# A change to a kernel

A Trainium2 kernel in raw Bass. Each change is traced through the code before it is run; then its result is given, and at the end why.

## The inputs

The reference program's inputs, by name, type and shape:

~~~text
x: float32 [32, 512, 512]
ctx_1024: float32 [32, 512, 512]
L0_xattn_q_norm_g: float32 [512]
L0_xattn_q_norm_b: float32 [512]
L0_xattn_kv_norm_g: float32 [512]
L0_xattn_kv_norm_b: float32 [512]
L0_xattn_Wq: float32 [512, 512]
L0_xattn_Wk: float32 [512, 512]
L0_xattn_Wv: float32 [512, 512]
L0_xattn_Wo: float32 [512, 512]
L0_xattn_bo: float32 [512]
~~~

## The kernel

This version passes the check below. Parts that the changes do not touch are left out, as marked.

~~~python
from contextlib import ExitStack
import concourse.bass as bass
from concourse import mybir
ALU = mybir.AluOpType
ACT = mybir.ActivationFunctionType
AX_X = mybir.AxisListType.X
AX_XY = mybir.AxisListType.XY
F32 = mybir.dt.float32
F32R = mybir.dt.float32r
P = 128
D = 512
NC = D // P
HEADS = 16
DH = D // HEADS
NZ = D // DH
HU = P // DH
NU = HEADS // HU
KROWS = 3 * DH
SROW = KROWS
SHIFTS = P - SROW
SCALE = float(DH) ** -0.5
# ... lines 22 to 24 left out
CHUNKS = len(TERMS) * NC // PARTS
NGEN = 3
NSCORE = 4
# ... lines 28 to 65 stand in the diff
    orders = [order.split() for order in ORDER[engine]]
    early = sum(int(t.partition("*")[2] or 1) for t in orders[NU - 1] if t.partition("*")[0] == "v")
    steps, of_batch = [], {"v": early}
    for s, order in enumerate(orders):
# ... lines 70 to 72 left out
        for token in order:
            kind, _, times = token.partition("*")
            for _i in range(int(times or 1)):
                count = of_batch if kind in OVER_BATCH else of_step
# ... lines 77 to 86 left out
PLAN_OF_ALL = {engine: items(engine) for engine in ORDER}
PLAN = PLAN_OF_ALL
# ... lines 89 to 94 left out
def first_of(plan, engine, s):
    return next(kind for kind, n, part in plan[engine][s] if kind in ("q", "k"))
for _n in range(2 * NC):
    _s = next(_i for _i in range(NU) if ("x", _n, 0) in PLAN["pe"][_i])
    _at = PLAN["pe"][_s].index(("x", _n, 0))
    assert _s > 1 or _s == 1 and _at > PLAN["pe"][1].index(("q" if _n < NC else "k", 0, PARTS - 1))
    for _i in range(_s, NU - 1):
        for _j, (_kind, _v, _part) in enumerate(PLAN["pe"][_i]):
            assert _n < NC or _kind != "v" or _i == _s and _j < _at
AFTER_ST = []
for _s in range(NU):
    _last = PLAN["pe"][_s].index(("st", NC - 1, HU - 1))
    AFTER_ST.append(next(_n for _kind, _n, _part in PLAN["pe"][_s][_last:] if _kind == "pv"))
SCORES = [[(_kind, HU * _n + _part) for _kind, _n, _part in PLAN["pe"][_s] if _kind in ("st", "s")] for _s in range(NU)]
SCORE_AT = {(_s, *_item): _i for _s in range(NU) for _i, _item in enumerate(SCORES[_s])}
PER_STEP = 2 * NC * HU
GEN = []
GEN_AT = {}
for _s in range(NU):
    for _kind, _n, _part in PLAN["pe"][_s]:
# ... lines 115 to 124 stand in the diff
def build(nc, x, ctx_in, q_g, q_b, kv_g, kv_b, wq, wk, wv, wo, bo, out):
    B = x.shape[0]
    with ExitStack() as es:
        def sb(name, shape, dt=F32):
            return es.enter_context(nc.sbuf_tensor(name, shape, dt))
        def ps(name):
            return es.enter_context(nc.psum_tensor(name, [P, D], F32))
        def sem(name):
            return es.enter_context(nc.semaphore(name))
        w_hl = {n: sb(f"w_{n}", [P, 2, NC, D], F32R) for n in "qkvo"}
        q_stack = sb("q_stack", [P, 2, HU, D], F32R)
        k_stack = sb("k_stack", [P, 2, HU, D], F32R)
        q_nat = sb("q_nat", [P, 2, D], F32R)
        k_nat = sb("k_nat", [P, 2, D], F32R)
# ... lines 139 to 158 stand in the diff
        moments = sb("moments", [P, 8, 2])
        neg_shift = sb("neg_shift", [P, 8])
        var_eps = sb("var_eps", [P, 8])
# ... lines 162 to 172 stand in the diff
        gen = [ps(f"gen{i}") for i in range(NGEN)]
        full = {k: sem(f"{k}_in_psum") for k in "vomzxqk"}
        free = {k: sem(f"{k}_out_of_psum") for k in "vomzxqk"}
        st_full = sem("st_full")
        s_full = sem("s_full")
        exp_done = sem("exp_done")
        max_done = sem("max_done")
        pv_done = sem("pv_done")
# ... lines 181 to 187 left out
        stack_used = sem("stack_used")
        q_stacked = sem("q_stacked")
        k_stacked = sem("k_stacked")
        pool_added = sem("pool_added")
        ctx_read = sem("ctx_read")
        ctx_hi = sem("ctx_hi")
        ctx_split = sem("ctx_split")
# ... lines 195 to 197 left out
        tile_loaded = [sem(f"tile_loaded{i}") for i in range(8)]
        ln_stats = sem("ln_stats")
        ln_aggr = sem("ln_aggr")
        ln_var = sem("ln_var")
# ... lines 202 to 207 stand in the diff
        w_loaded = {n: sem(f"w_{n}_loaded") for n in "qkvo"}
        cols_loaded = sem("cols_loaded")
        bias_mm = sem("bias_mm")
        bias_row = sem("bias_row")
        bias_turned = sem("bias_turned")
        bias_cols = sem("bias_cols")
# ... lines 214 to 216 left out
        bo_mm = sem("bo_mm")
# ... lines 218 to 228 left out
        def raw(ap):
            return ap.bitcast(F32)
        def valid(b):
            return not known(b) or 0 <= b < B
        def wait(eng, s, value):
            assert known(value) or value.min_val > 0
            if not known(value) or value > 0:
                eng.wait_ge(s, value)
        def last(b):
            return known(b) and b == B - 1
# ... lines 239 to 246 left out
        def gen_at(kind, n):
            return gen[GEN_AT[(kind, n)] % NGEN]
        def gen_bank(eng, b, kind, n):
            back = bank_before(GEN_AT[(kind, n)], len(GEN), NGEN)
            while back > -3 * len(GEN):
                kind2, off, n2, per = GEN[back % len(GEN)]
                b2 = b + off + back // len(GEN)
                if valid(b2):
                    wait(eng, free[kind2], b2 * per + n2 + 1)
                    break
                back = bank_before(back, len(GEN), NGEN)
            return gen_at(kind, n)
        def score_at(s, kind, i):
            return score[(PER_STEP * s + SCORE_AT[(s, kind, i)]) % NSCORE]
        def score_bank(eng, b, s, kind, i):
            back = bank_before(PER_STEP * s + SCORE_AT[(s, kind, i)], PER_STEP * NU, NSCORE)
            while back > -2 * PER_STEP * NU:
                b2, s2 = b + back // (PER_STEP * NU), back % (PER_STEP * NU) // PER_STEP
                kind2, i2 = SCORES[s2][back % PER_STEP]
# ... lines 266 to 281 left out
        def all_batches(eng, batch):
            batch(-1)
            batch(0)
            with eng.Fori(1, B - 1) as b:
                batch(b)
            batch(B - 1)
            batch(B)
        block = es.enter_context(nc.Block())
        @block.sync
        def _(sp):
            def prepare(b, s):
                if (b, s) == (-1, 1):
# ... lines 294 to 306 stand in the diff
                sp.dma_start(res[:, i % 2, :], x_v[NC * b + i]).then_inc(res_loaded[i % 2], 16)
            def batch(b):
                PLAN = plan_of(b)
                for s in range(NU):
                    if known(b):
                        prepare(b, s)
                    b1, u1 = unit(b, s, 1)
                    b2, u2 = unit(b, s, 2)
                    for kind, n, part in PLAN["sp"][s]:
                        if kind == "load" and valid(b + 1):
# ... lines 317 to 327 left out
                        if kind == "first_res" and valid(b):
                            load_residual(b, n)
                            if last(b):
                                load_residual(b, n + 2)
                        if kind == "store" and valid(b - 1):
                            wait(sp, act_out_free, 4 * (b - 1) + n + 2)
                            src = tok[:, n, :] if last(b - 1) else res[:, n % 2, :]
                            sp.dma_start(out_v[NC * (b - 1) + n], src).then_inc(stored[n % 2], 16)
            all_batches(sp, batch)
            for i in range(2):
                sp.wait_ge(stored[i], 16 * 2 * B)
        @block.gpsimd
# ... lines 340 to 357 stand in the diff
                    pool.wait_ge(cols_ready, 1)
                    pool.wait_ge(w_loaded["q"], 16)
                    for c in range(NC):
                        pool.tensor_scalar(by_dim("q", scaled("q", c)), by_head("q", probs[:, 0, c, :]),
                                           norm_cols[:, 0, c:c + 1], None, ALU.mult).then_inc(q_scaled, 1)
            def add(t, n):
# ... lines 364 to 374 stand in the diff
                    if known(b):
                        prepare(b, s)
                    bp, up = unit(b, s, -1)
                    for kind, n, part in PLAN["pool"][s]:
                        if kind == "add" and valid(b) and not (last(b) and s == NU - 1):
                            add(NU * b + s, n)
                        if kind == "ln" and valid(b + 1):
# ... lines 382 to 388 stand in the diff
                                               ALU.mult).then_inc(ln_shift, 1)
                        if kind == "res_add" and valid(b - 1) and not last(b - 1):
                            wait(pool, free["o"], 4 * (b - 1) + n + 1)
                            wait(pool, res_loaded[n % 2], 16 * (2 * (b - 1) + n // 2 + 1))
                            pool.tensor_tensor(res[:, n % 2], res[:, n % 2], act_out[:], ALU.add).then_inc(act_out_free, 1)
                        if kind == "split" and valid(bp):
                            wait(pool, ctx_hi, NU * bp + up + 1)
                            pool.tensor_tensor(ctx_hl[:, 1, up], ctx_n[:], raw(ctx_hl[:, 0, up]),
                                               ALU.subtract).then_inc(ctx_split, 1)
            all_batches(pool, batch)
# ... lines 399 to 405 stand in the diff
                act.wait_ge(w_loaded[name], 16)
                for c in range(NC):
                    if name in "qk":
                        act.wait_ge(q_scaled if name == "q" else k_scaled, c + 1)
                        act.activation(w_hl[name][:, 0, c, :], scaled(name, c), ACT.Identity).then_inc(w_hi, 1)
                    else:
                        act.activation(w_hl[name][:, 0, c, :], probs[:, n, c, :], ACT.Identity,
                                       scale=1.0 if gain is None else norm_cols[:, gain, c:c + 1]).then_inc(w_hi, 1)
            def prepare(b, s):
# ... lines 415 to 421 stand in the diff
                    high_weights(0, "q", 0)
                    high_weights(1, "k", 2)
                    act.wait_ge(bias_cols, 1)
# ... lines 425 to 428 left out
            def batch(b):
                PLAN = plan_of(b)
                for s in range(NU):
                    t = NU * b + s
                    b1, u1 = unit(b, s, 1)
                    b2, u2 = unit(b, s, 2)
                    bp, up = unit(b, s, -1)
                    for kind, n, part in PLAN["act"][s]:
# ... lines 437 to 452 stand in the diff
                        bv = b + (s == NU - 1)
                        if kind == "v" and valid(bv):
                            wait(act, full["v"], 4 * bv + n + 1)
                            wait(act, pv_done, 16 * (bv - 1) + 12 + n + 1)
                            act.activation(v_sb[:, n, :], gen_at("v", n)[:], ACT.Identity).then_inc(free["v"], 1)
                        if kind == "gelu" and valid(b - 1):
                            wait(act, o_biased, 4 * (b - 1) + n + 1)
                            if not last(b - 1):
                                wait(act, act_out_free, 4 * (b - 1) + n + 1)
# ... lines 462 to 468 stand in the diff
                        if kind == "x" and valid(b + 1):
                            wait(act, full["x"], 8 * (b + 1) + n + 1)
                            act.activation(xt["x" if n < NC else "c"][:, 0, :, P * (n % NC):P * (n % NC + 1)],
                                           gen_at("x", n)[:].rearrange("p (c n) -> p c n", c=NC),
                                           ACT.Identity).then_inc(x_hi, 1)
                        if kind == "q" and valid(b2):
                            wait(act, full["q"], NU * b2 + u2 + 1)
                            wait(act, q_stacked, 48 * (NU * b2 + u2))
                            act.activation(q_nat[:, 0, :], gen_at("q", u2)[:], ACT.Identity,
                                           bias=bias_q[:, u2:u2 + 1]).then_inc(q_hi, 1)
                            if known(b) and (b, s) == (-1, 2):
                                act.wait_ge(q_hi, 1)
                                act.wait_ge(stack_used, 1)
                                restack(act, u2, q_nat, q_stack, ((0, 0), (1, 0)), q_stacked)
                                act.wait_ge(free["q"], 1)
                                act.dma_start(raw(q_stack[2 * DH:3 * DH, u2 % 2, :, :]),
                                              raw(q_nat[:, 1, :])).then_inc(q_stacked, 16)
                        if kind == "k" and valid(b2):
                            wait(act, full["k"], NU * b2 + u2 + 1)
                            wait(act, k_stacked, 48 * (NU * b2 + u2))
                            act.activation(k_nat[:, 0, :], gen_at("k", u2)[:], ACT.Identity,
                                           bias=bias_k[:, u2:u2 + 1]).then_inc(k_hi, 1)
                        if kind == "mh" and valid(b1):
                            wait(act, full["m"], NU * b1 + u1 + 1)
                            wait(act, free["m"], NU * b1 + u1)
                            act.activation(max_cut[SROW:P, :], gen_at("m", u1)[SROW:P, 0:P], ACT.Identity,
                                           scale=cut_sign[SROW:P, 0:1]).then_inc(max_cut_done, 1)
# ... lines 496 to 502 stand in the diff
        def _(dve):
            dve.memset(maxes[:], 0.0)
            dve.memset(z_inv[:], 1.0).then_inc(stack_used, 2)
            dve.wait_ge(consts, 8)
            dve.tensor_reduce(chunk_mask[:], ident[:].rearrange("p (g c) -> p c g", c=NC), AX_X,
                              ALU.add).then_inc(mask_made, 1)
            dve.tensor_reduce(head_mask[:], ident[:].rearrange("p (g h c) -> p h g c", h=HU, c=NC), AX_XY,
                              ALU.add).then_inc(mask_made, 1)
            dve.wait_ge(cols_mm, 1)
            dve.tensor_copy(norm_cols[:], score[3][:, 0:4 * NC].rearrange("p (n c) -> p n c", c=NC)).then_inc(cols_ready, 1)
            def low_weights(n, name, gain):
                for c in range(NC):
# ... lines 515 to 520 left out
                    else:
                        dve.scalar_tensor_tensor(out=dst, in0=probs[:, n, c, :], scalar=norm_cols[:, gain, c:c + 1], in1=high,
                                                 op0=ALU.mult, op1=ALU.subtract).then_inc(w_ready, 1)
            def turned_row(n, name):
                dve.wait_ge(bias_mm, n + 1)
                for u in range(NU):
                    cols = slice(P * u, P * (u + 1))
                    mm = dve.tensor_copy(res[0:1, n, cols].rearrange("p (d j) -> p j d", j=HU),
                                         score[n][0:1, cols].rearrange("p (j d) -> p j d", d=DH))
                mm.then_inc(bias_row, 1)
            def prepare(b, s):
                if (b, s) == (-1, 2):
                    turned_row(0, "q")
                    turned_row(1, "k")
# ... lines 535 to 542 stand in the diff
                        dve.tensor_copy(k_stack[SROW:P, slot, :, :],
# ... lines 544 to 550 stand in the diff
                    dve.tensor_copy(bias_all[:], ctx_ps[:]).then_inc(bo_ready, 1)
                    low_weights(3, "o", None)
                    dve.wait_ge(bo_ready, 1)
            def low_part(dst, psum, hi, done, bias=None):
                if bias is None:
                    dve.tensor_tensor(dst, psum, raw(hi), ALU.subtract).then_inc(done, 1)
                else:
                    dve.scalar_tensor_tensor(out=dst, in0=psum, scalar=bias, in1=raw(hi), op0=ALU.add,
                                             op1=ALU.subtract).then_inc(done, 1)
            def batch(b):
                PLAN = plan_of(b)
                for s in range(NU):
                    b1, u1 = unit(b, s, 1)
                    b2, u2 = unit(b, s, 2)
                    bp, up = unit(b, s, -1)
                    t1, t2, tp = NU * b1 + u1, NU * b2 + u2, NU * bp + up
                    for kind, n, part in PLAN["dve"][s]:
                        if kind in ("q", "k") and known(b) and kind == first_of(PLAN, "dve", s):
                            prepare(b, s)
                        if kind == "s" and valid(b1):
                            i = NC * n + part
                            if i == 0:
                                wait(dve, full["m"], t1 - 1)
                            wait(dve, s_full, 16 * t1 + i + 1)
                            dve.tensor_reduce(maxes[:, u1 % 2, SROW + i:SROW + i + 1], score_at(s, "s", i)[:], AX_X, ALU.max,
                                              negate=True).then_inc(max_done, 1)
# ... lines 577 to 597 stand in the diff
                            wait(dve, ln_shift, k - 7)
                            dve.memset(spare[:, n:n + 1], 0.0)
                            dve.bn_aggr(moments[:, n, :], stats[:, n, :]).then_inc(ln_aggr, 1)
                        if kind == "lv" and valid(b + 1):
# ... lines 602 to 604 left out
                            dve.tensor_scalar(var_eps[:, n:n + 1], moments[:, n, 1:2], EPS, None, ALU.add)
                            dve.tensor_scalar(neg_mean[:, n:n + 1], moments[:, n, 0:1], -1.0, None,
                                              ALU.mult).then_inc(ln_var, 1)
                        if kind == "x" and valid(b + 1):
                            src = xt["x" if n < NC else "c"]
# ... lines 610 to 623 left out
                        if kind == "q" and valid(b2):
                            wait(dve, q_hi, t2 + 1)
                            low_part(q_nat[:, 1, :], gen_at("q", u2)[:], q_nat[:, 0, :], free["q"],
                                     bias_q[:, u2:u2 + 1])
                        if kind == "k" and valid(b2):
                            wait(dve, k_hi, t2 + 1)
                            low_part(k_nat[:, 1, :], gen_at("k", u2)[:], k_nat[:, 0, :], free["k"],
                                     bias_k[:, u2:u2 + 1])
                        if kind == "md" and valid(b1):
                            wait(dve, max_done, 16 * (t1 + 1))
                            dve.tensor_reduce(maxes[:, u1 % 2, SROW + SHIFTS // 2:P],
                                              maxes[:, u1 % 2, SROW:SROW + SHIFTS // 2].unsqueeze(2), AX_X,
                                              ALU.max).then_inc(max_copied, 1)
# ... lines 637 to 643 stand in the diff
        @block.tensor
# ... lines 645 to 651 stand in the diff
                    pe.wait_ge(w_loaded[name], 16)
                mm = pe.matmul(score[n][0:1, :], norm_cols[:, shift, c:c + 1], probs[:, n, c, :], start=(c == 0),
                               stop=(c == NC - 1))
                if c == NC - 1:
                    mm.then_inc(bias_mm, 1)
            def prepare(kind, b, s):
                if (kind, b, s) == ("q", -1, 2):
# ... lines 659 to 661 left out
                    for n in range(2):
                        for u in range(NU):
                            mm = pe.matmul(score[2][:, NU * n + u:NU * n + u + 1], res[0:1, n, P * u:P * (u + 1)],
# ... lines 665 to 669 left out
                if (kind, b, s) == ("q", -1, 3):
                    pe.wait_ge(w_loaded["v"], 16)
                    for u in range(NU):
                        for c in range(NC):
                            mm = pe.matmul(score[3][:, u:u + 1], probs[:, 2, c, P * u:P * (u + 1)],
                                           norm_cols[:, 3, c:c + 1], start=(c == 0), stop=(c == NC - 1))
                    mm.then_inc(bias_mm, 1)
                    pe.wait_ge(bias_cols, 2)
                    pe.wait_ge(w_loaded["o"], 16)
                    pe.wait_ge(bo_loaded, 16)
# ... lines 680 to 692 stand in the diff
                        for c in chunks:
                            mm = pe.matmul(last_bank(n)[:, :], ctx_hl[:, hs, c, P * n:P * (n + 1)],
                                           w_hl["o"][:, hm, c, :], start=(part == 0 and c == 0),
                                           stop=(part == len(TERMS) - 1 and c == NC - 1))
                    if NC - 1 in chunks:
                        mm.then_inc(full["o"], 1)
            def product(bank, stationary, moving, part):
                for i in range(CHUNKS * part, CHUNKS * (part + 1)):
                    (hs, hm), c = TERMS[i // NC], i % NC
                    mm = pe.matmul(bank[:, :], stationary(hs, c), moving(hm, c), start=(i == 0),
                                   stop=(i == len(TERMS) * NC - 1))
                return mm
            def batch(b):
                PLAN = plan_of(b)
                for s in range(NU):
                    b1, u1 = unit(b, s, 1)
                    b2, u2 = unit(b, s, 2)
                    bp, up = unit(b, s, -1)
                    t, t1, t2, tp = NU * b + s, NU * b1 + u1, NU * b2 + u2, NU * bp + up
                    for kind, n, part in PLAN["pe"][s]:
# ... lines 713 to 716 left out
                        if kind == "st" and valid(b):
                            i = HU * n + part
                            if i == 0:
                                wait(pe, shift_rows, NC * (t + 1))
                            pe.matmul(score_bank(pe, b, s, "st", i)[:, :], k_stack[:, s % 2, part, P * n:P * (n + 1)],
                                      q_stack[:, s % 2, part, :], start=True, stop=True).then_inc(st_full, 1)
                        if kind == "s" and valid(b1):
                            i = NC * n + part
                            if i == 0:
                                wait(pe, q_stacked, 48 * (t1 + 1))
# ... lines 727 to 767 stand in the diff
                            if s == NU - 1 and n == 0 and part == 0:
                                wait(pe, free["x"], 8 * (bv + 1))
                            mm = product(bank, lambda h, c: xt["c"][:, h, c, P * n:P * (n + 1)],
                                         lambda h, c: w_hl["v"][:, h, c, :], part)
                            if part == PARTS - 1:
                                mm.then_inc(full["v"], 1)
                        if kind == "o" and valid(b - 1) and last(b - 1):
                            if n == 0 and part == 0:
                                wait(pe, ctx_split, NU * b)
                                last_products(range(NC), (NC - 1,))
                            continue
                        if kind == "o" and valid(b - 1):
                            if n == 0 and part == 0:
                                wait(pe, ctx_split, NU * b)
                            bank = gen_bank(pe, b, "o", n) if part == 0 else gen_at("o", n)
                            mm = product(bank, lambda h, c: ctx_hl[:, h, c, P * n:P * (n + 1)],
                                         lambda h, c: w_hl["o"][:, h, c, :], part)
                            if part == PARTS - 1:
                                mm.then_inc(full["o"], 1)
                        if kind == "x" and valid(b + 1):
                            bank = gen_bank(pe, b, "x", n)
# ... lines 789 to 795 stand in the diff
                                if n == NC:
                                    pe.wait_ge(cols_ready, 1)
                                bias_row_chunk(0, "q", 1, n - NC)
                        if kind in ("q", "k") and valid(b2):
                            bank = gen_bank(pe, b, kind, u2) if part == 0 else gen_at(kind, u2)
                            if part == 0 and u2 == 0:
                                wait(pe, free["x"], 8 * b2 + (NC if kind == "q" else 2 * NC))
                            src = xt["x" if kind == "q" else "c"]
                            mm = product(bank, lambda h, c: w_hl[kind][:, h, c, P * u2:P * (u2 + 1)],
                                         lambda h, c: src[:, h, c, :], part)
                            if part == PARTS - 1:
                                mm.then_inc(full[kind], 1)
                        if kind == "m" and valid(b1):
                            bank = gen_bank(pe, b, "m", u1)
# ... lines 810 to 816 left out
def kernel(**inputs):
# ... lines 818 to 822 left out
    for name in _INS:
        a = np.ascontiguousarray(inputs[name])
        arrays[f"in_{name}"] = a
        args.append(nc.dram_tensor(f"in_{name}", a.shape, mybir.dt.from_np(a.dtype), kind="ExternalInput").ap())
    shape = arrays["in_x"].shape
    args.append(nc.dram_tensor("out_0", shape, F32, kind="ExternalOutput").ap())
# ... lines 829 to 831 left out
~~~

## The check

Each version is built for the chip and then run in the instruction-level simulator with its race detector on. The run must end, and the outputs must be finite and agree with the reference within bounds. A version can fail by a data race, a semaphore race, a deadlock, NaN or inf, wrong values, a read of memory that it has not written, or a refusal by the build. The simulator fills memory that was never written with NaN and refuses most reads of bytes that still belong to an earlier tile.

## Change 1, to the kernel above

~~~diff
--- before.py
+++ after.py
@@ -28,38 +28,34 @@
 OVER_BATCH = ("v", "o", "gelu", "res_add", "store", "res", "load", "ln", "la", "lv", "norm", "x", "first_res", "ob")
 ORDER = {
     "pe": (
-        "q*3 v q*2 v q v st*2 v*2 s st v s st s v*2 st s st s z v st*3 s v*2 st*2 s st k v s*4 pv st s st*2 o s "
-        "st s k s*2 pv m k o*2 k o k*2",
-        "o st*2 o st*3 q st q*4 st q st*3 z x k*3 x st*2 x st k*2 s k st s st*2 pv s x s x s x s pv s x s*2 o*3 "
-        "s*2 x o s o*2 s o s o*2 s o s o*3 m",
-        "o*4 s o s k s k s st k s st z st s st s q st q st s st*2 k st*3 k s st k st*4 pv s*2 q s q s*2 q s*2 q "
-        "pv m",
-        "k q k v q v k*2 st*3 k st*2 q st*2 k q st q st q st*2 z st*4 v st v s*3 pv s*2 v s*2 v s*2 v s v s*2 v*2 "
-        "s*2 v s*2 v pv m",
+        "q*6 st*2 v*2 s st s st v*2 s st*2 s v*2 st s st s v*2 s st*2 s v*2 st s*2 st v*2 st s st s st s st s pv s*2 m k*6 pv",
+        "st*4 q*2 st q*3 o q k*2 o st k*2 st o st k*2 st o x st s o s pv s st o st*2 s x o s st x o st s st s o x*2 s x o s x s o s x s*2 o s*3 m pv",
+        "k*2 o st s o s k o k s o st s st o s st o k*2 o st s o st s st o s*2 o st*2 o s st s o st s st s st s st*2 s*2 st pv m q*6 pv",
+        "k*2 st*2 k*2 st*2 k*2 st q*2 st*2 q*2 st q*2 st*2 pv st*3 s*2 st*2 s st s*4 v*2 s*2 v*2 s*2 v*2 s*2 v*2 s*2 v*2 s v*2 pv m",
     ),
     "act": (
-        "q st*4 v st*8 norm v split norm*2 st*4 mh mx*4 k",
-        "st*6 gelu q st x st*2 norm st*4 x k st*2 norm x norm st x*2 norm x norm x*2 gelu mh gelu mx*4 split",
-        "gelu st*12 k split st*4 q mh mx*4",
-        "st*6 k st*5 q st*4 split st v*2 mh mx*4",
+        "q cc st*10 norm v st*6 v mh mx*2 split mx k mx",
+        "norm cc st*6 q st*2 x st norm k st norm st norm st*2 x st x st*2 x norm gelu x norm*2 x*3 mh mx split gelu mx*3",
+        "st cc st*4 k st*3 gelu st*6 gelu st*2 mh mx*2 split mx*2 q",
+        "st cc st*5 k st*6 q st*4 v*2 mh mx split mx*3",
     ),
     "dve": (
-        "q s ln s*2 la ln lv s ln s la*2 zt s zr lv zb s cn ln lv s la s*3 lv s*5 md ml ln*2 k ob",
-        "ln la*2 q zt lv*2 x la zr ln zb cn lv s la x k lv s x s*2 x*2 s*2 x s*3 x s*2 x s ob s*4 md ob ml",
-        "s ob s*6 zt s zr zb cn s k s*7 md q ml",
-        "k zt zr zb cn q s*16 md ml",
+        "q s*2 ln s*2 la ln lv s*5 la lv s*4 ln s zt s la zr s md zb ln lv cn ln ml la*2 k",
+        "lv ln lv ln la*2 q s x s k lv s ln s*2 x*2 lv s la lv x s x s*2 zt x ob x zr s*2 x zb s*2 cn s ob s*2 md ml",
+        "s*7 k s ob s*4 zt s*2 zr ob zb s*2 cn md ml q",
+        "k s*3 q s*8 zt s zr s*2 zb s cn s md ml",
     ),
     "pool": (
-        "ln*3 split add*6 res_add ln*3",
-        "ln*2 add*5 res_add add res_add split res_add",
-        "split add*6",
-        "add split add*5",
+        "ln*2 add*2 ln add*2 split add*2",
+        "ln*2 add*2 ln*3 add res_add add*2 split res_add add",
+        "add*2 res_add add*2 res_add split add*2",
+        "add*5 split add",
     ),
     "sp": (
-        "load*8 rq rk store res",
-        "rq rk store res store",
-        "store first_res rk rq first_res",
-        "rq rk",
+        "load*8 rq rk",
+        "rq rk store res",
+        "rk rq store res store*2",
+        "rq rk first_res*2",
     ),
 }
 def items(engine):
@@ -115,10 +111,11 @@
         if _part == 0 and _kind in ("v", "o", "x"):
             GEN_AT[(_kind, _n)] = len(GEN)
             GEN.append((_kind, {"v": _s // (NU - 1), "o": -1, "x": 1}[_kind], _n, 2 * NC if _kind == "x" else NC))
-        if _part == 0 and _kind in ("q", "k", "m", "z"):
-            _off = _s + {"q": 2, "k": 2, "m": 1, "z": -1}[_kind]
-            GEN_AT[(_kind, _off % NU)] = len(GEN)
-            GEN.append((_kind, _off // NU, _off % NU, NU))
+        if _part == 0 and (_kind in ("q", "k", "m") or (_kind, _n) == ("pv", 0)):
+            _off = _s + {"q": 2, "k": 2, "m": 1, "pv": -1}[_kind]
+            _unit = "z" if _kind == "pv" else _kind
+            GEN_AT[(_unit, _off % NU)] = len(GEN)
+            GEN.append((_unit, _off // NU, _off % NU, NU))
 def bank_before(i, count, banks):
     batch, at = divmod(i, count)
     return i - banks if at >= banks else batch * count - 1 - (count - 1 - at) % banks
@@ -139,20 +136,21 @@
         xt = {"x": sb("xT", [P, 2, NC, D], F32R), "c": sb("cT", [P, 2, NC, D], F32R)}
         v_sb = sb("v_sb", [P, NC, D])
         probs = sb("probs", [P, NC, HU, D])
+        sums = sb("sums", [P, HU, D])
         ctx_hl = sb("ctx_hl", [P, 2, NU, D], F32R)
         ctx_n = sb("ctx_n", [P, D])
-        tok = sb("tok", [P, 2 * NC, D])
+        ctx_raw = sb("ctx_raw", [P, D])
+        tok = sb("tok", [P, NC, D])
         res = sb("res", [P, 2, D])
         act_out = sb("act_out", [P, D])
         bias_all = sb("bias_all", [P, D])
         z_inv = sb("z_inv", [P, NZ])
         ident = sb("ident", [P, P])
-        ones = sb("ones", [P, P])
+        ones = sb("ones", [P, DH])
         maxes = sb("maxes", [P, 2, P])
         max_cut = sb("max_cut", [P, P], F32R)
-        max_hl = sb("max_hl", [P, P], F32R)
-        cut_sign = sb("cut_sign", [P, 1])
-        low_row = sb("low_row", [P, 1])
+        row_consts = sb("row_consts", [P, 3])
+        cut_sign, low_row, minus_half = (row_consts[:, n:n + 1] for n in range(3))
         chunk_mask = sb("chunk_mask", [P, NC])
         head_mask = sb("head_mask", [P, HU])
         stats = sb("stats", [P, 8, 6])
@@ -162,11 +160,8 @@
         neg_mean = sb("neg_mean", [P, 8])
         spare = sb("spare", [P, 8])
         rstd = sb("rstd", [P, 8])
-        minus_half = sb("minus_half", [P, 1])
-        bias_q = sb("bias_q", [P, NU])
-        bias_k = sb("bias_k", [P, NU])
-        bias_v = sb("bias_v", [P, NU])
-        norm_rows = sb("norm_rows", [4 * NC, P])
+        bias_qkv = sb("bias_qkv", [P, 3, NU])
+        bias_q, bias_k, bias_v = (bias_qkv[:, n, :] for n in range(3))
         norm_cols = sb("norm_cols", [P, 4, NC])
         score = [ps(f"score{i}") for i in range(NSCORE)]
         ctx_ps = ps("ctx")
@@ -202,6 +197,7 @@
         ln_rstd = sem("ln_rstd")
         ln_done = sem("ln_done")
         ln_shift = sem("ln_shift")
+        z_turned = sem("z_turned")
         z_inverted = sem("z_inverted")
         z_spread = sem("z_spread")
         consts = sem("consts")
@@ -294,13 +290,13 @@
                     for n, (name, w) in enumerate((("q", wq), ("k", wk), ("v", wv), ("o", wo))):
                         sp.dma_start(probs[:, n], w.rearrange("(c p) n -> p c n", p=P)).then_inc(w_loaded[name], 16)
             def load_tile(b, i):
-                if valid(b - 1):
-                    wait(sp, full["x"], 8 * (b - 1) + i + 1)
+                if valid(b - 1) or i >= NC:
+                    wait(sp, full["x"], 8 * b + i - NC + 1)
                 src = x_v[NC * b + i] if i < NC else c_v[NC * b + i - NC]
-                sp.dma_start(tok[:, i, :], src).then_inc(tile_loaded[i], 16)
+                sp.dma_start(tok[:, i % NC, :], src).then_inc(tile_loaded[i], 16)
             def load_residual(b, i):
                 if last(b):
-                    wait(sp, full["x"], 8 * (B - 1) + i + 1)
+                    wait(sp, full["x"], 8 * (B - 1) + i + NC + 1)
                     sp.dma_start(tok[:, i, :], x_v[NC * b + i]).then_inc(tile_loaded[i], 16)
                     return
                 wait(sp, stored[i % 2], 16 * (2 * b + i // 2))
@@ -340,18 +336,18 @@
         def _(pool):
             pool.memset(ident[:], 0.0).then_inc(consts, 1)
             pool.memset(ones[:], 1.0).then_inc(consts, 1)
-            pool.memset(minus_half[:], -0.5).then_inc(consts, 1)
-            pool.memset(low_row[:], 0.0).then_inc(consts, 1)
-            pool.memset(cut_sign[:], 1.0).then_inc(consts, 1)
+            pool.memset(minus_half, -0.5).then_inc(consts, 1)
+            pool.memset(low_row, 0.0).then_inc(consts, 1)
+            pool.memset(cut_sign, 1.0).then_inc(consts, 1)
             pool.memset(act_out[:], 0.0).then_inc(act_out_free, 1)
             pool.wait_ge(consts, 5)
             pool.affine_select(out=ident[:], in_=ident[:], compare_op=ALU.not_equal, fill=1.0, base=0,
                                pattern=[[-1, P]], channel_multiplier=1).then_inc(consts, 1)
             pool.wait_ge(consts, 6)
-            pool.affine_select(out=cut_sign[:], in_=cut_sign[:], compare_op=ALU.is_ge, fill=-1.0,
+            pool.affine_select(out=cut_sign, in_=cut_sign, compare_op=ALU.is_ge, fill=-1.0,
                                base=SROW + SHIFTS // 2 - 1, pattern=[[0, 1]], channel_multiplier=-1).then_inc(consts, 1)
             pool.wait_ge(consts, 7)
-            pool.affine_select(out=low_row[:], in_=low_row[:], compare_op=ALU.is_ge, fill=1.0,
+            pool.affine_select(out=low_row, in_=low_row, compare_op=ALU.is_ge, fill=1.0,
                                base=SROW + SHIFTS // 2 - 1, pattern=[[0, 1]], channel_multiplier=-1).then_inc(consts, 1)
             def prepare(b, s):
                 if (b, s) == (-1, 2):
@@ -364,11 +360,12 @@
                 c, half = n // 2, n % 2
                 heads = slice(HU // 2 * half, HU // 2 * (half + 1))
                 wait(pool, exp_done, 16 * t + HU * (c + 1) + 2 * (half + 1))
-                wait(pool, pv_done, 4 * t + c + 2)
-                if c > 0:
+                if c == 0:
+                    wait(pool, full["z"], t)
+                else:
                     wait(pool, pool_added, 6 * t + n - 1)
-                pool.tensor_tensor(probs[:, c + 1, heads], probs[:, c + 1, heads], probs[:, c, heads],
-                                   ALU.add).then_inc(pool_added, 1)
+                before = probs[:, 0, heads] if c == 0 else sums[:, heads]
+                pool.tensor_tensor(sums[:, heads], probs[:, c + 1, heads], before, ALU.add).then_inc(pool_added, 1)
             def batch(b):
                 PLAN = plan_of(b)
                 for s in range(NU):
@@ -382,7 +379,7 @@
                             k = 8 * (b + 1) + n
                             wait(pool, ln_var, k + 1)
                             wait(pool, ln_done, k - 7)
-                            pool.tensor_tensor(rstd[:, n:n + 1], var_eps[:, n:n + 1], minus_half[:],
+                            pool.tensor_tensor(rstd[:, n:n + 1], var_eps[:, n:n + 1], minus_half,
                                                ALU.pow).then_inc(ln_rstd, 1)
                             wait(pool, ln_rstd, k + 1)
                             pool.tensor_tensor(neg_shift[:, n:n + 1], neg_mean[:, n:n + 1], rstd[:, n:n + 1],
@@ -399,7 +396,7 @@
         @block.scalar
         def _(act):
             for n, col in enumerate((q_g, q_b, kv_g, kv_b)):
-                act.dma_start(norm_rows[NC * n:NC * (n + 1), :],
+                act.dma_start(raw(max_cut[NC * n:NC * (n + 1), :]),
                               col.rearrange("(c p) -> c p", p=P)).then_inc(cols_loaded, 16)
             act.dma_start(bias_all[0:1, :], bo.rearrange("(a n) -> a n", a=1)).then_inc(bo_loaded, 16)
             def high_weights(n, name, gain):
@@ -415,7 +412,7 @@
                 if (b, s) == (-1, 2):
                     act.wait_ge(cols_ready, 1)
                     act.wait_ge(w_loaded["k"], 16)
-                    act.wait_ge(full["x"], NC)
+                    act.wait_ge(full["x"], 2 * NC)
                     for c in range(NC):
                         act.activation(by_dim("k", scaled("k", c)), by_head("k", probs[:, 1, c, :]), ACT.Identity,
                                        scale=norm_cols[:, 2, c:c + 1]).then_inc(k_scaled, 1)
@@ -437,16 +434,20 @@
                         if kind in ("q", "k") and known(b) and kind == first_of(PLAN, "act", s):
                             prepare(b, s)
                         if kind == "st" and valid(b):
-                            if n < 3 and part % 2 == 0:
-                                wait(act, pool_added, 6 * (t - 1) + 2 * n + part // 2 + 1)
-                            if n == 3 and part == 0:
-                                wait(act, full["z"], t)
+                            if part % 2 == 0:
+                                wait(act, pool_added, 6 * (t - 1) + 2 * max(n - 1, 0) + part // 2 + 1)
+                            if part == 0:
+                                wait(act, pv_done, 4 * (t - 1) + n + 1)
                             i = HU * n + part
                             wait(act, st_full, 16 * t + i + 1)
                             act.activation(probs[:, n, part, :], score_at(s, "st", i)[:], ACT.Exp,
                                            scale=SCALE).then_inc(exp_done, 1)
+                        if kind == "cc" and valid(bp):
+                            wait(act, pv_done, 4 * (NU * bp + up) + 4)
+                            wait(act, free["z"], NU * bp + up)
+                            act.activation(ctx_raw[:], ctx_ps[:], ACT.Identity).then_inc(ctx_read, 1)
                         if kind == "split" and valid(bp):
-                            wait(act, ctx_read, NU * bp + up + 1)
+                            wait(act, free["z"], NU * bp + up + 1)
                             if up == 0:
                                 wait(act, full["o"], NC * b)
                             act.activation(ctx_hl[:, 0, up, :], ctx_n[:], ACT.Identity).then_inc(ctx_hi, 1)
@@ -462,7 +463,7 @@
                             dst = v_sb[:, n, :] if last(b - 1) else act_out[:]
                             act.activation(dst, o_bank(b - 1, n)[:], ACT.Gelu).then_inc(free["o"], 1)
                         if kind == "norm" and valid(b + 1):
-                            tile = tok[:, n, :]
+                            tile = tok[:, n % NC, :]
                             wait(act, ln_shift, 8 * (b + 1) + n + 1)
                             act.activation(tile, tile, ACT.Identity, bias=neg_shift[:, n:n + 1],
                                            scale=rstd[:, n:n + 1]).then_inc(ln_done, 1)
@@ -496,7 +497,7 @@
                         if kind == "mx" and valid(b1):
                             wait(act, free["m"], NU * b1 + u1 + 1)
                             act.activation(q_stack[SROW:P, u1 % 2, :, P * n:P * (n + 1)],
-                                           raw(max_hl[SROW:P, :]).unsqueeze(1).to_broadcast([SHIFTS, HU, P]),
+                                           raw(max_cut[SROW:P, :]).unsqueeze(1).to_broadcast([SHIFTS, HU, P]),
                                            ACT.Identity, scale=chunk_mask[SROW:P, n:n + 1]).then_inc(shift_rows, 1)
             all_batches(act, batch)
         @block.vector
@@ -535,8 +536,8 @@
                     low_weights(0, "q", 0)
                     low_weights(1, "k", 2)
                     dve.wait_ge(bias_turned, 1)
-                    dve.tensor_copy(bias_q[:], score[2][:, 0:NU])
-                    dve.tensor_copy(bias_k[:], score[2][:, NU:2 * NU]).then_inc(bias_cols, 1)
+                    dve.tensor_copy(bias_q, score[2][:, 0:NU])
+                    dve.tensor_copy(bias_k, score[2][:, NU:2 * NU]).then_inc(bias_cols, 1)
                     dve.wait_ge(bias_cols, 1)
                     dve.wait_ge(mask_made, 2)
                     for slot in range(2):
@@ -544,7 +545,7 @@
                                         head_mask[SROW:P, :].unsqueeze(2).to_broadcast([SHIFTS, HU, D])).then_inc(mask_made, 1)
                 if (b, s) == (-1, 3):
                     dve.wait_ge(bias_mm, 3)
-                    dve.tensor_copy(bias_v[:], score[3][:, 0:NU]).then_inc(bias_cols, 1)
+                    dve.tensor_copy(bias_v, score[3][:, 0:NU]).then_inc(bias_cols, 1)
                     low_weights(2, "v", 2)
                 if (b, s) == (0, 0):
                     dve.wait_ge(bo_mm, 1)
@@ -577,21 +578,21 @@
                         if kind == "zt" and valid(bp):
                             wait(dve, full["z"], tp + 1)
                             wait(dve, ctx_split, tp)
-                            dve.transpose(ctx_n[:], gen_at("z", up)[:]).then_inc(free["z"], 1)
+                            dve.transpose(ctx_n[:], gen_at("z", up)[:]).then_inc(z_turned, 1)
                         if kind == "zr" and valid(bp):
-                            wait(dve, free["z"], tp + 1)
+                            wait(dve, z_turned, tp + 1)
                             dve.reciprocal(z_inv[:], ctx_n[:].rearrange("p (b c) -> p b c", c=DH)[:, :, 0]).then_inc(z_inverted, 1)
                         if kind == "zb" and valid(bp):
                             wait(dve, z_inverted, tp + 1)
-                            dve.transpose(ctx_n[:].rearrange("p (b c) -> p b c", c=DH),
+                            dve.transpose(gen_at("z", up)[:].rearrange("p (b c) -> p b c", c=DH),
                                           z_inv[:].unsqueeze(2).to_broadcast([P, NZ, DH])).then_inc(z_spread, 1)
                         if kind == "cn" and valid(bp):
                             wait(dve, z_spread, tp + 1)
-                            wait(dve, pv_done, 4 * tp + 4)
-                            dve.tensor_tensor(ctx_n[:], ctx_ps[:], ctx_n[:], ALU.mult).then_inc(ctx_read, 1)
+                            wait(dve, ctx_read, tp + 1)
+                            dve.tensor_tensor(ctx_n[:], ctx_raw[:], gen_at("z", up)[:], ALU.mult).then_inc(free["z"], 1)
                         if kind == "ln" and valid(b + 1):
                             wait(dve, tile_loaded[n], 16 * (b + 2))
-                            dve.bn_stats(stats[:, n, :], tok[:, n, :]).then_inc(ln_stats, 1)
+                            dve.bn_stats(stats[:, n, :], tok[:, n % NC, :]).then_inc(ln_stats, 1)
                         if kind == "la" and valid(b + 1):
                             k = 8 * (b + 1) + n
                             wait(dve, ln_stats, k + 1)
@@ -637,7 +638,7 @@
                         if kind == "ml" and valid(b1):
                             wait(dve, max_cut_done, t1 + 1)
                             wait(dve, shift_rows, NC * t1)
-                            dve.scalar_tensor_tensor(out=max_hl[SROW:P, :], in0=gen_at("m", u1)[SROW:P, 0:P],
+                            dve.scalar_tensor_tensor(out=max_cut[SROW:P, :], in0=gen_at("m", u1)[SROW:P, 0:P],
                                                      scalar=low_row[SROW:P, 0:1], in1=raw(max_cut[SROW:P, :]),
                                                      op0=ALU.mult, op1=ALU.add).then_inc(free["m"], 1)
             all_batches(dve, batch)
@@ -645,7 +646,7 @@
         def _(pe):
             pe.wait_ge(consts, 8)
             pe.wait_ge(cols_loaded, 16 * 4)
-            pe.matmul(score[3][:, 0:4 * NC], norm_rows[:], ident[0:4 * NC, 0:4 * NC], start=True, stop=True,
+            pe.matmul(score[3][:, 0:4 * NC], raw(max_cut[0:4 * NC, :]), ident[0:4 * NC, 0:4 * NC], start=True, stop=True,
                       is_transpose=True).then_inc(cols_mm, 1)
             def bias_row_chunk(n, name, shift, c):
                 if c == 0:
@@ -680,13 +681,23 @@
                     for u in range(NU):
                         pe.matmul(ctx_ps[:, :], bias_v[:, u:u + 1].to_broadcast([P, P]), probs[:, 3, u, :],
                                   start=(u == 0), stop=False)
-                    pe.matmul(ctx_ps[:, :], ones[0:1, :], bias_all[0:1, :], start=False, stop=True).then_inc(bo_mm, 1)
+                    pe.matmul(ctx_ps[:, :], ones[0:1, 0:1].to_broadcast([1, P]), bias_all[0:1, :], start=False, stop=True).then_inc(bo_mm, 1)
                 if kind == "v" and b + s // (NU - 1) == 0:
                     pe.wait_ge(w_ready, 12)
                 if (kind, b, s) == ("st", 0, 0):
                     pe.wait_ge(mask_made, 4)
                     pe.wait_ge(bo_ready, 1)
                     pe.wait_ge(w_ready, 16)
+            def values(t, u, pair):
+                wait(pe, exp_done, 16 * t + 8 * pair + 8)
+                for c in (2 * pair, 2 * pair + 1):
+                    for j in range(HU):
+                        lo = P * u + DH * j
+                        mm = pe.matmul(ctx_ps[DH * j:DH * (j + 1), :], v_sb[:, c, lo:lo + DH], probs[:, c, j, :],
+                                       start=(c == 0), stop=(c == NC - 1))
+                        if pair == AFTER_ST[u] and c % 2 == 0 and j == 0:
+                            mm.then_inc(stack_used, 1)
+                    mm.then_inc(pv_done, 1)
             def last_products(tiles, chunks):
                 for n in tiles:
                     for part, (hs, hm) in enumerate(TERMS):
@@ -727,41 +738,34 @@
                                 wait(pe, k_stacked, 48 * (t1 + 1))
                             pe.matmul(score_bank(pe, b, s, "s", i)[:, :], q_stack[0:KROWS, u1 % 2, n, P * part:P * (part + 1)],
                                       k_stack[0:KROWS, u1 % 2, n, :], start=True, stop=True).then_inc(s_full, 1)
-                        if (kind, n) == ("pv", 1) and last(b) and s == NU - 1:
-                            wait(pe, ctx_split, NU * B - 2)
-                            for kind2, count in (("z", NU * B - 1), ("m", NU * B), ("q", NU * B), ("k", NU * B),
-                                                 ("x", 2 * NC * B), ("v", NC * B), ("o", NC * (B - 1))):
-                                wait(pe, free[kind2], count)
-                            last_products((0, 1), (0, 1))
+                        if kind == "pv" and n == 0 and valid(bp):
+                            bank = gen_bank(pe, b, "z", up)
+                            at_end = last(bp) and up == NU - 1
+                            if at_end:
+                                wait(pe, ctx_split, NU * B - 2)
+                                for kind2, count in (("z", NU * B - 1), ("m", NU * B), ("q", NU * B), ("k", NU * B),
+                                                     ("x", 2 * NC * B), ("v", NC * B), ("o", NC * (B - 1))):
+                                    wait(pe, free[kind2], count)
+                            else:
+                                wait(pe, pool_added, 6 * tp + 6)
+                            for c in range(NC if at_end else 1):
+                                for j in range(HU):
+                                    mm = pe.matmul(bank[DH * j:DH * (j + 1), :], ones[:, 0:DH],
+                                                   probs[:, c, j, :] if at_end else sums[:, j, :], start=(c == 0),
+                                                   stop=(not at_end or c == NC - 1))
+                            mm.then_inc(full["z"], 1)
+                            if at_end:
+                                last_products((0, 1), (0, 1))
+                                wait(pe, ctx_split, NU * B - 1)
+                                last_products((0, 1), (2,))
+                                wait(pe, exp_done, 16 * NU * B)
+                                last_products((2, 3), (0, 1, 2))
                         if kind == "pv" and valid(b):
-                            wait(pe, exp_done, 16 * t + 8 * n + 8)
                             if n == 0:
                                 wait(pe, ctx_read, t)
                             if s == 0:
                                 wait(pe, free["v"], 4 * b + 2 * n + 2)
-                            for c in (2 * n, 2 * n + 1):
-                                for j in range(HU):
-                                    lo = P * s + DH * j
-                                    mm = pe.matmul(ctx_ps[DH * j:DH * (j + 1), :], v_sb[:, c, lo:lo + DH],
-                                                   probs[:, c, j, :], start=(c == 0), stop=(c == NC - 1))
-                                    if n == AFTER_ST[s] and c % 2 == 0 and j == 0:
-                                        mm.then_inc(stack_used, 1)
-                                mm.then_inc(pv_done, 1)
-                        if kind == "z" and valid(bp):
-                            bank = gen_bank(pe, b, "z", up)
-                            summed = not (last(bp) and up == NU - 1)
-                            if summed:
-                                wait(pe, pool_added, 6 * tp + 6)
-                            for c in (NC - 1,) if summed else range(NC):
-                                for j in range(HU):
-                                    mm = pe.matmul(bank[DH * j:DH * (j + 1), :], ones[:, 0:DH], probs[:, c, j, :],
-                                                   start=(summed or c == 0), stop=(c == NC - 1))
-                            mm.then_inc(full["z"], 1)
-                            if not summed:
-                                wait(pe, ctx_split, NU * B - 1)
-                                last_products((0, 1), (2,))
-                                wait(pe, exp_done, 16 * NU * B)
-                                last_products((2, 3), (0, 1, 2))
+                            values(t, s, n)
                         bv = b + (s == NU - 1)
                         if kind == "v" and valid(bv):
                             bank = gen_bank(pe, b, "v", n) if part == 0 else gen_at("v", n)
@@ -789,7 +793,7 @@
                             wait(pe, ln_done, 8 * (b + 1) + n + 1)
                             for c in range(NC):
                                 mm = pe.matmul(bank[:, P * c:P * (c + 1)],
-                                               tok[:, n, P * c:P * (c + 1)], ident[:], start=True,
+                                               tok[:, n % NC, P * c:P * (c + 1)], ident[:], start=True,
                                                stop=True, is_transpose=True)
                             mm.then_inc(full["x"], 1)
                             if known(b) and b == -1 and n >= NC:
~~~

### Trace

1. The hunks, in order.
 - ORDER: new token orders for all five queues. `z` leaves "pe", `cc` joins "act", and the "sp" order becomes `load*8 rq rk`, `rq rk store res`, `rk rq store res store*2`, `rq rk first_res*2`.
 - GEN: bank entry `z` now comes from the token `pv` with n = 0.
 - Buffers: `sums` and `ctx_raw` are added; `tok` shrinks from 2*NC to NC slots; `ones` becomes [P, DH]; `max_hl` and `norm_rows` fold into `max_cut`; small columns are packed into `row_consts` and `bias_qkv`.
 - Semaphore `z_turned` is added.
 - sp: `load_tile` and `load_residual` wait on new `full["x"]` counts.
 - pool: sums go to `sums`, with waits on `full["z"]` instead of `pv_done`.
 - act: gains are loaded into `max_cut`; the `st` waits change; `cc` copies `ctx_ps`; `split` and `norm` are re-aimed.
 - dve: `zt`, `zr`, `zb`, `cn`, `ml` change buffers and semaphores.
 - pe: `values` is added, the z products move to `pv` 0, and `tok[:, n % NC]` is read.

2. `probs` and `sums`. For unit t, pool add n = 0 reads `probs[:, 0]` and `probs[:, 1]`. Could act overwrite them for t+1 too early? `6 * (t - 1) + 2 * max(n - 1, 0) + part // 2 + 1` gives, for n = 0 and n = 1, the add of c = 0 for the same half; n = 2 gives add 2 or 3; n = 3 gives add 4 or 5. `pv_done, 4 * (t - 1) + n + 1` covers the PE read. `sums` is rewritten at c = 0 only after `full["z"]` reaches t, so the product of unit t-1 has read it; later adds wait `6 * t + n - 1`, the same half's previous add. Closed.

3. The context path. `cc` waits `pv_done` 4*tp+4 and then reads `ctx_ps`; PE waits `ctx_read` ≥ t before the next unit's first `pv`. `ctx_raw` is rewritten only after `free["z"]` ≥ tp, the previous `cn`. `zt` writes `ctx_n` after `ctx_split` ≥ tp; `zr` waits `z_turned`; `zb` writes the z bank after `z_inverted`, which follows `zt`'s read; `cn` reads one PSUM tensor (the z bank) and one SBUF tensor, within the one-PSUM-input limit that the Trainium skill's PSUM page gives VectorE. Every `zb` write is fp32. Closed.

4. `max_cut`. Rows 0–15 hold the gains and biases, read once by the opening transpose. `mh` writes rows 96–127, `ml` updates them in place at the same addresses, and `mx` reads after `free["m"]`. The next `mh` follows `mx` on the act queue, and `ml` still waits `shift_rows`. Does `mh` write before the earlier `mx` has read? `ml` of the previous unit was gated, but `mh` names only `full["m"]` and `free["m"]`. PE's `m` for that unit stands behind the step's first `st`, which waits `shift_rows`, `NC * (t + 1)`, and so for the previous `mx` operations, and `mh` waits `full["m"]`; no failure is established here.

5. `tok` halved. Each slot now serves tiles i and i+4 of a batch. The load of tile i ≥ 4 waits `full["x"], 8 * b + i - NC + 1`. For batch 1 that is tile 4: 9, tile 5: 10, tile 6: 11, tile 7: 12. Those counts are the transposes of tiles 0–3 of the same batch 1. For i < 4 the value is 8*b + i - 3, which for tile 0 of batch 1 is 5: tile 4 of batch 0. The data order is right.

6. Where does SP stand while it waits? The "sp" order for step 0 is `load*8 rq rk`, so eight loads precede that step's `rq` and `rk` on one in-order queue, and `wait_ge` stops the queue. The call behind `kind == "load" and valid(b + 1)` is left out; `ln` waits `tile_loaded[n], 16 * (b + 2)`, so the tiles loaded are those of batch b+1. At b = 0, step 0, SP must see `full["x"]` ≥ 12 before it reaches `rq`.

7. Can PE reach 12 without that `rq`? The x transposes of batch 1 are all in step 1 of b = 0, and `x` n waits `ln_done, 8 * (b + 1) + n + 1`, from act's `norm` n. Act's step 0 holds one `norm` (n = 0). Act's step 1 begins `norm cc st*6 q st*2 x st norm`: `norm` 1, then `q`, and only later `norm` 2. The act `q` there has s = 1, so u2 = 3 and b2 = 0: `wait(act, q_stacked, 48 * (NU * b2 + u2))` = 144. That needs units 0, 1 and 2 fully restacked.

8. Could q_stacked reach 144 by another path? Unit 2's q is produced by the `q` of step 0 (u2 = 2). The only act-side restack printed is under `(b, s) == (-1, 2)`, which is unit 0. All other restacks carry the tokens `rq`/`rk`, and those exist only in the "sp" order. The lines for `rq` are left out. If `rq` handles u2, unit 2 is stacked in SP step 0, after the loads. If it lagged to u1, unit 2 would come in step 1, later still. Either way it stands behind load 7.

9. The cycle, with numbers, at b = 0:
 - SP at the load of tile 6 of batch 1 waits `full["x"]` ≥ 11.
 - The eleventh x is tile 2, which waits `ln_done` ≥ 11, act's `norm` 2.
 - Act's `norm` 2 stands behind step 1's `q`, which waits `q_stacked` ≥ 144.
 - `q_stacked` 144 needs SP's `rq`, queued behind tiles 6 and 7.
 
 Tiles 4 and 5 do get through (x 0 and x 1 need only `norm` 0 and 1), so SP stops at tile 6.

10. PE shows the same knot independently: its step 1 issues one `x`, then `st`, then the first `s` (unit 2), which waits `q_stacked` ≥ 48*3. The second x stands after that `s`, so full x cannot pass 9 and SP may already stop at tile 5. The earlier order had the same `load*8` in front, but its `load_tile` waited for `8 * (b - 1) + i + 1`, the previous batch's transposes, long done.

11. Does the warm-up batch avoid it? At b = -1, step 0 has b2 = -1, so its `q` and `rq` units are not valid. Step 1 runs x freely: norm needs only the loads, and x needs only norm and free banks. SP passes load 7 and continues. At b = 0, `valid(1)` holds, since `batch(0)`, then `batch(B - 1)`, with the loop between, imply B ≥ 2. The cycle is therefore reached.

12. Remaining places, briefly. `load_residual` at the last batch waits `8 * (B - 1) + i + NC + 1`, tile i+4's transpose, the right occupant. `ones[0:1, 0:1].to_broadcast([1, P])` has one partition on both operands. The packed constants write the same columns as before. No earlier failure appears in these.

13. Weighing: the new same-batch wait in `load_tile` puts SP ahead of its own `rq`, and act and PE both need that `rq` before they can produce the awaited transposes. The stop depends on queue order alone, not on timing. The forecast is a deadlock in the first full batch, before any output of that batch.

Verdict before the run: it deadlocks (chance of passing: 5 in 100).

### Result

The version deadlocked.

~~~text
DeadlockException: Deadlock detected!
simulate(): machine quiescent with 29 timeline(s) still parked — deadlock:
  core 0 I-2283: parked on SemWait { wait: SyncWait { sync_type: semaphore, id: 145, ant_name: Some("tile_loaded7"), wait_mode: sem_ge_imm, wait_value: Some(16), wait_reg: None }, receive_overhead_ns: 7 }
  core 0 I-3453: parked on SemWait { wait: SyncWait { sync_type: semaphore, id: 111, ant_name: Some("x_out_of_psum"), wait_mode: sem_ge_imm, wait_value: Some(2), wait_reg: None }, receive_overhead_ns: 12 }
  core 0 I-413: parked on SemWait { wait: SyncWait { sync_type: semaphore, id: 148, ant_name: Some("ln_var"), wait_mode: sem_ge_imm, wait_value: Some(7), wait_reg: None }, receive_overhead_ns: 35 }
[cut]
~~~

## Why change 1 failed

Another version passed the same check. Against the failing version (the hunks that bear on the fault; 5 others are left out):

~~~diff
--- before.py
+++ after.py
@@ -28,34 +28,35 @@
 OVER_BATCH = ("v", "o", "gelu", "res_add", "store", "res", "load", "ln", "la", "lv", "norm", "x", "first_res", "ob")
 ORDER = {
     "pe": (
-        "q*6 st*2 v*2 s st s st v*2 s st*2 s v*2 st s st s v*2 s st*2 s v*2 st s*2 st v*2 st s st s st s st s pv s*2 m k*6 pv",
-        "st*4 q*2 st q*3 o q k*2 o st k*2 st o st k*2 st o x st s o s pv s st o st*2 s x o s st x o st s st s o x*2 s x o s x s o s x s*2 o s*3 m pv",
-        "k*2 o st s o s k o k s o st s st o s st o k*2 o st s o st s st o s*2 o st*2 o s st s o st s st s st s st*2 s*2 st pv m q*6 pv",
-        "k*2 st*2 k*2 st*2 k*2 st q*2 st*2 q*2 st q*2 st*2 pv st*3 s*2 st*2 s st s*4 v*2 s*2 v*2 s*2 v*2 s*2 v*2 s*2 v*2 s v*2 pv m",
+        "q*6 v*2 st*4 v st v st v st*3 v st*2 v st*2 v st*2 v st s v s*2 v s*3 v s k s*2 pv s*4 k s k s k s k*2 m",
+        "q*6 x*2 st*4 x*2 st k*3 st k st*3 k st k st o st*2 o st*2 o st s o s*2 o s o pv s*2 x*3 s*4 o*4 s o s o "
+        "s o s o s o*2 s o*5 m o*3",
+        "x s*6 st*2 q st q st q st*2 q st*2 q st*2 q st*2 s st*3 s st s*4 pv s*4 k*5 m k",
+        "q*6 k st*4 k st*2 k st k st*2 k st*3 k st*2 v st*2 v*2 s*5 pv s*2 v s*2 v s v s v s*2 v s v s*2 v*3 m",
     ),
     "act": (
-        "q cc st*10 norm v st*6 v mh mx*2 split mx k mx",
-        "norm cc st*6 q st*2 x st norm k st norm st norm st*2 x st x st*2 x norm gelu x norm*2 x*3 mh mx split gelu mx*3",
-        "st cc st*4 k st*3 gelu st*6 gelu st*2 mh mx*2 split mx*2 q",
-        "st cc st*5 k st*6 q st*4 v*2 mh mx split mx*3",
+        "q st*16 cc v norm*2 v norm*2 split k mh mx*4",
+        "q x*2 st x*2 st*15 k cc norm gelu norm*3 x*3 gelu*2 mh split x mx*4",
+        "gelu st*16 q cc split mh k mx*4",
+        "q st*16 k cc split v*2 mh mx*4",
     ),
     "dve": (
-        "q s*2 ln s*2 la ln lv s*5 la lv s*4 ln s zt s la zr s md zb ln lv cn ln ml la*2 k",
-        "lv ln lv ln la*2 q s x s k lv s ln s*2 x*2 lv s la lv x s x s*2 zt x ob x zr s*2 x zb s*2 cn s ob s*2 md ml",
-        "s*7 k s ob s*4 zt s*2 zr ob zb s*2 cn md ml q",
-        "k s*3 q s*8 zt s zr s*2 zb s cn s md ml",
+        "q ln la ln la ln la ln la lv*4 s*9 zt zr zb cn s*7 md k ml",
+        "q x*4 ln la ln lv la ln lv la ln lv la lv s*2 ob s zt zr zb cn s k s*2 x*3 s*5 ob s*5 md ob ml",
+        "ob s*6 x s*3 q s*3 zt zr zb cn s*4 md ml k",
+        "q s*5 zt zr zb cn k s*11 md ml",
     ),
     "pool": (
-        "ln*2 add*2 ln add*2 split add*2",
-        "ln*2 add*2 ln*3 add res_add add*2 split res_add add",
-        "add*2 res_add add*2 res_add split add*2",
-        "add*5 split add",
+        "ln*4 add*6 split",
+        "ln*4 res_add add*4 res_add add res_add add split",
+        "res_add add*6 split",
+        "add*6 split",
     ),
     "sp": (
-        "load*8 rq rk",
-        "rq rk store res",
-        "rk rq store res store*2",
-        "rq rk first_res*2",
+        "load*4 rq rk",
+        "load*4 rq store rk",
+        "res store*2 first_res res store first_res rq rk",
+        "rq rk",
     ),
 }
 def items(engine):
~~~

The cycle closes in the warm-up batch, b = -1. With `tok` halved, `load_tile` waits `full["x"], 8 * b + i - NC + 1`; for batch 0, tile 7, that is 4, so x 3 must be transposed.

On PE, counting six parts per product, step 1 opens banks in the order q, o 0, k, x 0, z, x 1, o 1, x 2, x 3. With `NGEN = 3`, x 3 takes x 1's bank and waits `free["x"]` ≥ 2, the printed `x_out_of_psum` wait.

DVE has five `ln` in step 0. Its step 1, `lv ln lv ln la*2 q s x s k lv s ln s*2 x*2 lv`, runs x 0, then ln 7, then x 1. Ln 7 waits `tile_loaded7` ≥ 16, as printed. Thus load 7 needs x 3, x 3 needs DVE's x 1, and x 1 stands behind ln 7. Pool's `ln_var` ≥ 7 needs lv 6, also behind it.

The deciding rule comes from the code: bank reuse and same-batch tile waits against one in-order queue. The repaired order puts `x*4` ahead of ln 4 on "dve", hoists x on "pe" and splits the loads. That cures it. The Trainium skill gives VectorE a strict FIFO queue, so a chip would likely hang too. The passing kernel had a `tok` slot per tile, so batch 0's loads waited for nothing.

The trace in hindsight. The outcome was reached by a wrong cause: the trace found the new same-batch wait, but placed the cycle in SP's `rq` at b = 0.

Step 11 is false: "Step 1 runs x freely" and "SP passes load 7 and continues". Load 7 needs `full["x"]` ≥ 4, and x 3 waits on DVE's x 1, behind ln 7. Step 13's "first full batch" falls with it; the stop is at b = -1.

Step 9's "Tiles 4 and 5 do get through" is also false: tile 5 needs 10, and the second x stands behind PE's `s`, as step 10 noticed.

The b = 0 cycle rests partly on left-out `rq` lines and was not run. The passing version avoids it by `load*4` with early x. DVE's order was never traced.

To carry over. When halving a buffer makes a load wait for the same batch's earlier tiles, walk the warm-up batch through every queue, including the order in which the consumer frees rotating PSUM banks relative to its own wait for the later tiles.
